# A change to a kernel

A Trainium2 kernel in raw Bass. Each change is traced through the code before it is run; then its result is given, and at the end why.

## The inputs

From the reference program:

~~~python
kernel_name = 'mk_seq_preln_d1_jaxref_r4_785af5'
~~~

The reference program's inputs, by name, type and shape:

~~~text
L0_attn_x: float32 [32, 512, 256]
L0_attn_Wq: float32 [256, 256]
L0_attn_Wk: float32 [256, 256]
L0_attn_Wv: float32 [256, 256]
L0_attn_Wu: float32 [256, 256]
L0_attn_bu: float32 [256]
L0_ffn_W_r: float32 [256, 256]
L0_ffn_W_k: float32 [256, 256]
L0_ffn_W_v: float32 [256, 256]
L0_ffn_mu_r: float32 [256]
L0_ffn_mu_k: float32 [256]
~~~

## The kernel

This version passes the check below. Parts that the changes do not touch are left out, as marked.

~~~python
from contextlib import ExitStack
import concourse.bass as bass
from concourse import mybir
ALU = mybir.AluOpType
ACT = mybir.ActivationFunctionType
AX = mybir.AxisListType
F32 = mybir.dt.float32
F32R = mybir.dt.float32r
BF16 = mybir.dt.bfloat16
P = 128
B, T, C = 32, 512, 256
H, D = 16, 16
HALF = D // 2
CB = C // P
TC = T // P
GH = 4
NG = H // GH
UNITS = NG * TC
SCORES = UNITS * GH
LEAD = 7
COPIES = 3
SROWS = COPIES * D
MROWS = 2
PAIRS = H // 2
VW = D + 1
SLOTS = 2
EPS = 1e-5
FIRST, LAST = -3, B + 1
LOOP_FROM, LOOP_PAIRS = 2, 13
CONSTS = 7
LOOP_TO = LOOP_FROM + 2 * LOOP_PAIRS
class Seq:
    def __init__(self, add, i=None):
        self.add, self.i = add, i
    def plus(self, d):
        return Seq(self.add + d, self.i)
    def active(self):
        return self.i is not None or 0 <= self.add < B
    def index(self, eng):
        return self.add if self.i is None else eng.snap(self.i * 2 + self.add)
    def has(self, per, n):
        return self.i is not None or per * self.add + n > 0
    def count(self, per, n):
        if self.i is None:
            return min(max(per * self.add + n, 0), per * B)
        assert per * self.add + n > 0
        return self.i * (2 * per) + (per * self.add + n)
def layer_kernel(nc, x, wq, wk, wv, wu, bu, w_r, w_k, w_v, mu_r, mu_k, cos_t, sin_t, out):
    scratch = nc.dram_tensor("parts_scratch", [2, 2, 2 * D, H * T], F32)
    with ExitStack() as ctx:
        def sb(name, shape, dt=F32):
            return ctx.enter_context(nc.sbuf_tensor(name, shape, dt))
        def sem(name):
            return ctx.enter_context(nc.semaphore(name))
        ident = sb("ident", [P, P])
        WEIGHTS = ("q", "k", "v", "u", "r", "fk", "fv")
        w_hi = {n: sb("w_hi_" + n, [P, CB, C], F32R) for n in WEIGHTS}
        w_lo = {n: sb("w_lo_" + n, [P, CB, C], F32R) for n in WEIGHTS}
        cos_sb = sb("cos_sb", [P, T])
        sin_sb = sb("sin_sb", [P, T])
        bu_sb = sb("bu_sb", [P, C])
        mhalf = sb("mhalf", [P, 2])
        mu_sb = sb("mu_sb", [P, 2, CB])
        q_st = [sb(f"q_st{n}", [P, PAIRS, T], F32R) for n in range(2)]
        k_st = [sb(f"k_st{n}", [P, PAIRS, T], F32R) for n in range(2)]
        v_ext = [sb(f"v_ext{n}", [P, TC, H * VW + 32 - VW]) for n in range(2)]
        probs = sb("probs", [P, SLOTS, GH, T])
        xn = sb("xn", [P, TC, C])
        xnT_hi = sb("xnT_hi", [P, CB, T], F32R)
        xnT_lo = sb("xnT_lo", [P, CB, T], F32R)
        stats1 = sb("stats1", [P, TC, 6])
        mv1 = sb("mv1", [P, TC, 2])
        rs1 = sb("rs1", [P, TC])
        nm1 = sb("nm1", [P, TC])
        ve1 = sb("ve1", [P, TC])
        mean1 = sb("mean1", [P, TC])
        rope_t = sb("rope_t", [P, 2, T])
        parts = sb("parts", [P, 2, 2, 2, T], F32R)
        rot = parts[:, :, 1, :, :].bitcast(F32)
        mx = sb("mx", [P, H * TC])
        mparts = sb("mparts", [GH * TC, MROWS, P], F32R)
        inv = sb("inv", [P, T // 32])
        attn = sb("attn", [P, T])
        attnT = sb("attnT", [P, CB, T])
        y = [sb(f"y{n}", [P, TC, C]) for n in range(2)]
        yn = sb("yn", [P, TC, C])
        ynT = sb("ynT", [P, CB, T + 1])
        sums = ynT[:, 0, 1:T + 1]
        stats2 = sb("stats2", [P, TC, 6])
        mv2 = sb("mv2", [P, TC, 2])
        rs2 = sb("rs2", [P, TC])
        nm2 = sb("nm2", [P, TC])
        ve2 = sb("ve2", [P, TC])
        mean2 = sb("mean2", [P, TC])
        mixT = yn[:, :, :].rearrange("p (o c) d -> p o (c d)", o=CB)
        xrT = sb("xrT", [P, CB, T])
        r_hi = sb("r_hi", [P, CB, T], F32R)
        r_lo = sb("r_lo", [P, CB, T], F32R)
        f_hi = sb("f_hi", [P, CB, T], F32R)
        f_lo = sb("f_lo", [P, CB, T], F32R)
        gate = sb("gate", [P, TC, C])
        st_ps = ctx.enter_context(nc.psum_tensor("st_ps", [P, 2, T], F32))
        s_ps = ctx.enter_context(nc.psum_tensor("s_ps", [P, 2, T], F32))
        pv_ps = ctx.enter_context(nc.psum_tensor("pv_ps", [P, 2, T], F32))
        d_ps = ctx.enter_context(nc.psum_tensor("d_ps", [P, 2, T], F32))
        w_qk_in, w_in, c_in, ident_ok, const_ok = sem("w_qk_in"), sem("w_in"), sem("c_in"), sem("ident_ok"), sem("const_ok")
        wT_ready, w_hi_done, wT_done = sem("wT_ready"), sem("w_hi_done"), sem("wT_done")
        x_in, xres_in, parts_out, stack_in = sem("x_in"), sem("xres_in"), sem("parts_out"), sem("stack_in")
        mrow_in, attn_in, out_stored = sem("mrow_in"), sem("attn_in"), sem("out_stored")
        st_ready, s_ready, pv_done = sem("st_ready"), sem("s_ready"), sem("pv_done")
        xT_ready, qk_ready, v_ready = sem("xT_ready"), sem("qk_ready"), sem("v_ready")
        mt_ready, wu_ready, yT_ready = sem("mt_ready"), sem("wu_ready"), sem("yT_ready")
        k_ready, r_ready, o_ready = sem("k_ready"), sem("r_ready"), sem("o_ready")
        exp_done, xn_done, xnT_done = sem("exp_done"), sem("xn_done"), sem("xnT_done")
        v_done, hi_done = sem("v_done"), sem("hi_done")
        yn_done, ynT_done = sem("yn_done"), sem("ynT_done")
        xnT_split = sem("xnT_split")
        r_hi_done, r_lo_done = sem("r_hi_done"), sem("r_lo_done")
        f_hi_done, f_lo_done = sem("f_hi_done"), sem("f_lo_done")
        a_hi_done, a_lo_done = sem("a_hi_done"), sem("a_lo_done")
        relu_done, tanh_done = sem("relu_done"), sem("tanh_done")
        max_done, msplit = sem("max_done"), sem("msplit")
        ln1_stat, ln2_stat = sem("ln1_stat"), sem("ln2_stat")
        ln1_scale, ln2_scale = sem("ln1_scale"), sem("ln2_scale")
        norm_step, attn_done = sem("norm_step"), sem("attn_done")
        res_done, gated = sem("res_done"), sem("gated")
        qk_done, rope_step = sem("qk_done"), sem("rope_step")
        sub2 = sem("sub2")
        bu_added, diff_done, shift_done = sem("bu_added"), sem("diff_done"), sem("shift_done")
        ksq_done, out_done = sem("ksq_done"), sem("out_done")
        dve_passed, sp_passed = sem("dve_passed"), sem("sp_passed")
        JOBS = [("O", -2, 1, gated, 2, 2), ("V", 1, 0, v_done, 2, 1), ("M", 0, 1, msplit, 8, 4),
                ("V", 1, 1, v_done, 2, 2), ("XT", 2, 0, xnT_split, 2, 1), ("XT", 2, 1, xnT_split, 2, 2),
                ("WU", -1, 0, res_done, 2, 1), ("WU", -1, 1, res_done, 2, 2), ("M", 0, 2, msplit, 8, 6),
                ("Q", 2, 0, qk_done, 4, 1), ("Q", 2, 1, qk_done, 4, 2),
                ("YT", -1, 0, ynT_done, 2, 1), ("YT", -1, 1, ynT_done, 2, 2),
                ("K", 2, 0, qk_done, 4, 3), ("M", 0, 3, msplit, 8, 8), ("K", 2, 1, qk_done, 4, 4),
                ("FK", -1, 0, relu_done, 2, 1), ("FK", -1, 1, relu_done, 2, 2),
                ("R", -1, 0, tanh_done, 2, 1), ("M", 1, 0, msplit, 8, 2), ("R", -1, 1, tanh_done, 2, 2),
                ("O", -1, 0, gated, 2, 1)]
        assert len(JOBS) % 2 == 0
        NUMBER = {(name, n): k for k, (name, _, n, *_) in enumerate(JOBS)}
        BANK = {job: k % 2 for job, k in NUMBER.items()}
        DENSE = ["O1", "V0", "V1", "XT", "WU0", "WU1", "Q0", "Q1", "YT", "K0", "K1", "FK0", "FK1", "R0", "R1", "O0"]
        MAX_T = {1: (0, 1), 5: (0, 2), 9: (0, 3), 13: (1, 0)}
        def bank_reader(b, n):
            while True:
                n -= 2
                if n < 0:
                    n += len(JOBS)
                    b = b.plus(-1)
                if b.i is None and b.add < FIRST:
                    return None
                _, d, _, done, per, k = JOBS[n]
                if b.plus(d).active():
                    return done, b.plus(d).count(per, k)
        def weight_bank(w):
            return (d_ps, st_ps, s_ps, pv_ps)[w // 2][:, w % 2, :]
        def steps(eng, body, first=FIRST):
            for b in range(first, LOOP_FROM):
                body(Seq(b), b % 2)
            with eng.Fori(0, LOOP_PAIRS) as i:
                for par in range(2):
                    body(Seq(LOOP_FROM + par, i), par)
            for b in range(LOOP_TO, LAST + 1):
                body(Seq(b), b % 2)
        def first(s):
            return s.i is None and s.add == 0
        def head_at(p):
            return PAIRS * (p % 2) + p // 2
        def row_max_at(b, u, j):
            n = GH * (u + LEAD) + j
            return (b, n) if n < SCORES else (b.plus(1), n - SCORES)
        def max_place(n):
            pair, half, qc = n // 8, 1 - n % 2, n % 8 // 2
            return half, pair, qc
        block = ctx.enter_context(nc.Block())
        @block.sync
        def _(sp):
            sp.dma_start(xn[:, :, :], x[0].rearrange("(c p) d -> p c d", p=P)).then_inc(x_in, 16)
            for w, src in enumerate((wq, wk, wv, wu, w_r, w_k, w_v)):
                dst, src = probs[:, w // GH, w % GH, :], src.rearrange("(o p) c -> p o c", p=P)
                if WEIGHTS[w] != "u":
                    sp.dma_start(dst.rearrange("p (o c) -> p o c", o=CB), src).then_inc(w_qk_in if w < 2 else w_in, 16)
                    continue
                for e in range(2):
                    for o in range(CB):
                        sp.dma_start(dst.rearrange("p (o i e c) -> p o i e c", o=CB, i=CB, e=2)[:, :, o, e, :],
                                     src.rearrange("p o (e i c) -> p o e i c", e=2, i=CB)[:, :, e, o, :]).then_inc(w_in, 16)
            sp.dma_start(cos_sb[:, :], cos_t).then_inc(c_in, 16)
            sp.dma_start(sin_sb[:, :], sin_t).then_inc(c_in, 16)
            sp.dma_start(bu_sb[:, :], bu.rearrange("(a c) -> a c", a=1).to_broadcast([P, C])).then_inc(c_in, 16)
            for n, mu in enumerate((mu_r, mu_k)):
                for o in range(CB):
                    sp.dma_start(mu_sb[:, n, o:o + 1],
                                 mu[o * P:(o + 1) * P].rearrange("(p a) -> p a", a=1)).then_inc(c_in, 16)
            def carry_wait(b):
                if b.i is not None:
                    sp.sem_inc(sp_passed, 1)
            def step(b, par):
                def store_out():
                    s = b.plus(-2)
                    if s.active():
                        n = s.index(sp)
                        sp.wait_ge(out_done, s.count(2, 2))
                        carry_wait(b)
                        sp.dma_start(out[n].rearrange("(c p) d -> p c d", p=P),
                                     gate[:, :, :]).then_inc(out_stored, 16)
                def load_stacks(go):
                    s = b.plus(1)
                    if not s.active():
                        return
                    if b.i is None and b.add <= 0:
                        sp.wait_ge(const_ok, 7)
                    if go == 0:
                        sp.wait_ge(parts_out, s.count(32, 32))
                        carry_wait(b)
                        if b.plus(-1).has(SCORES, SCORES):
                            sp.wait_ge(st_ready, b.plus(-1).count(SCORES, SCORES))
                    n = 1 - par
                    for half in range(2):
                        row, cols = 64 * half, slice(half * PAIRS * T, (half + 1) * PAIRS * T)
                        src_q, src_k = scratch[n, 0][:, cols], scratch[n, 1][:, cols]
                        twice = bass.AP(src_q.tensor, src_q.offset, [[H * T, D], [0, 2], [1, PAIRS * T]])
                        both = bass.AP(src_k.tensor, src_k.offset, [[H * T, D], [D * H * T, 2], [1, PAIRS * T]])
                        if go == 0:
                            pieces = ((q_st[n], row, 2 * D, twice), (k_st[n], row, 2 * D, both))
                        else:
                            pieces = ((q_st[n], row + 2 * D, D, src_q[D:2 * D]), (k_st[n], row + 2 * D, D, src_k[0:D]))
                        for dst, at, count, src in pieces:
                            sp.dma_start(dst[at:at + count, :, :].bitcast(F32).rearrange("p h t -> p (h t)"),
                                         src).then_inc(stack_in, 16)
                def move_attn(s, g):
                    if not s.active():
                        return
                    sp.wait_ge(attn_done, s.count(4, g + 1))
                    carry_wait(b)
                    if g == 0:
                        if s.plus(-1).has(2, 2):
                            sp.wait_ge(wu_ready, s.plus(-1).count(2, 2))
                    for j in range(GH):
                        row = P * (g // 2) + 64 * (j % 2) + D * (2 * (g % 2) + j // 2)
                        sp.dma_start(attnT[row % P:row % P + D, row // P, :],
                                     attn[32 * j:32 * j + D, :]).then_inc(attn_in, 16)
                def move_max(s, g):
                    if not s.active():
                        return
                    sp.wait_ge(msplit, s.count(8, 2 * g + 2))
                    dst = q_st[(s.add) % 2]
                    for half in range(2):
                        for m in range(MROWS):
                            row = 64 * half + SROWS + m
                            sp.dma_start(dst[row:row + 1, 2 * g:2 * g + 2, :].bitcast(F32)
                                         .rearrange("p h (c t) -> p (h c) t", c=TC),
                                         mparts[half * 2 * TC:(half + 1) * 2 * TC, m, :].bitcast(F32)).then_inc(mrow_in, 16)
                def load_residual():
                    if b.active():
                        n = b.index(sp)
                        if b.plus(-2).has(2, 2):
                            sp.wait_ge(out_done, b.plus(-2).count(2, 2))
                        carry_wait(b)
                        sp.dma_start(y[par][:, :, :], x[n].rearrange("(c p) d -> p c d", p=P)).then_inc(xres_in, 16)
                def load_x():
                    s = b.plus(3)
                    if s.active():
                        n = s.index(sp)
                        sp.wait_ge(xT_ready, b.plus(2).count(2, 2))
                        carry_wait(b)
                        sp.dma_start(xn[:, :, :], x[n].rearrange("(c p) d -> p c d", p=P)).then_inc(x_in, 16)
                def store_parts(s, half, t):
                    if s.active():
                        sp.wait_ge(sub2, s.count(2, t + 1))
                        carry_wait(b)
                        if s.plus(-2).has(128, 128):
                            sp.wait_ge(stack_in, s.plus(-2).count(128, 128))
                        sp.dma_start(scratch[half, t].rearrange("(k r i) (h c) -> (i h) (k r) c", k=2, r=2, h=H),
                                     parts[:, t, :, :, :].bitcast(F32).rearrange("p k r c -> p (k r) c")).then_inc(parts_out, 16)
                move_attn(b.plus(-1), 3)
                move_max(b, 1)
                store_out()
                store_parts(b.plus(1), 1 - par, 1)
                load_stacks(0)
                move_max(b, 2)
                load_stacks(1)
                load_x()
                move_attn(b, 0)
                load_residual()
                move_max(b, 3)
                move_attn(b, 1)
                move_max(b.plus(1), 0)
                move_attn(b, 2)
                store_parts(b.plus(2), par, 0)
            steps(sp, step, FIRST + 1)
            sp.wait_ge(out_stored, 16 * B)
        @block.gpsimd
        def _(pool):
            nc.gpsimd.memset(ident[:, :], 0.0).then_inc(ident_ok, 1)
            pool.wait_ge(ident_ok, 1)
            nc.gpsimd.affine_select(out=ident[:, :], in_=ident[:, :], compare_op=ALU.not_equal, fill=1.0, base=0,
                                    pattern=[[-1, P]], channel_multiplier=1).then_inc(ident_ok, 1)
            pool.wait_ge(ident_ok, 2)
            nc.gpsimd.memset(mhalf[:, :], -0.5).then_inc(const_ok, 1)
            pool.wait_ge(const_ok, 1)
            def step(b, par):
                def finish():
                    s = b.plus(-2)
                    if s.active():
                        for n in range(2):
                            pool.wait_ge(gated, s.count(2, n + 1))
                            t = gate[:, 2 * n:2 * n + 2, :]
                            nc.gpsimd.tensor_tensor(t, t, y[par][:, 2 * n:2 * n + 2, :], ALU.add).then_inc(out_done, 1)
                def add_bu():
                    s = b.plus(-1)
                    if s.active():
                        pool.wait_ge(xres_in, s.count(16, 16))
                        nc.gpsimd.tensor_tensor(y[1 - par][:, :, :], y[1 - par][:, :, :],
                                                bu_sb[:, :].rearrange("p (a c) -> p a c", a=1)
                                                .to_broadcast([P, TC, C]), ALU.add).then_inc(bu_added, 1)
                def rope_mults(t, r):
                    s = b.plus(2)
                    if s.active() and not first(s):
                        k = 6 * t + 2 * r
                        pool.wait_ge(qk_done, s.count(4, 2 * t + r + 1))
                        if r == 0:
                            if s.plus(-1).has(32, 32):
                                pool.wait_ge(parts_out, s.plus(-1).count(32, 32))
                            nc.gpsimd.tensor_tensor(rot[:, t, 1, :], rope_t[:, 0, :], sin_sb[:, :],
                                                    ALU.mult).then_inc(rope_step, 1)
                            nc.gpsimd.tensor_tensor(rot[:, t, 0, :], rope_t[:, 0, :], cos_sb[:, :],
                                                    ALU.mult).then_inc(rope_step, 1)
                        else:
                            pool.wait_ge(rope_step, s.count(12, k))
                            nc.gpsimd.tensor_tensor(rope_t[:, 0, :], rope_t[:, 1, :], cos_sb[:, :],
                                                    ALU.mult).then_inc(rope_step, 1)
                            pool.wait_ge(rope_step, s.count(12, k + 1))
                            nc.gpsimd.tensor_tensor(rope_t[:, 1, :], rope_t[:, 1, :], sin_sb[:, :],
                                                    ALU.mult).then_inc(rope_step, 1)
                def rope_sums(t):
                    s = b.plus(2)
                    if s.active() and not first(s):
                        pool.wait_ge(rope_step, s.count(12, 6 * t + 3))
                        nc.gpsimd.tensor_tensor(rot[:, t, 1, :], rot[:, t, 1, :], rope_t[:, 0, :],
                                                ALU.add).then_inc(rope_step, 1)
                        pool.wait_ge(rope_step, s.count(12, 6 * t + 4))
                        nc.gpsimd.tensor_tensor(rot[:, t, 0, :], rot[:, t, 0, :], rope_t[:, 1, :],
                                                ALU.subtract).then_inc(rope_step, 1)
                def low_parts(t):
                    s = b.plus(2)
                    if s.active() and not first(s):
                        pool.wait_ge(hi_done, s.count(2, t + 1))
                        nc.gpsimd.tensor_tensor(parts[:, t, 1, :, :], rot[:, t, :, :], parts[:, t, 0, :, :],
                                                ALU.subtract).then_inc(sub2, 1)
                def difference(o):
                    s = b.plus(-1)
                    if s.active():
                        pool.wait_ge(ynT_done, s.count(2, o + 1))
                        if s.plus(-1).has(2, o + 1):
                            pool.wait_ge(r_lo_done, s.plus(-1).count(2, o + 1))
                        nc.gpsimd.tensor_tensor(xrT[:, o, :], ynT[:, o, 1:T + 1], ynT[:, o, 0:T],
                                                ALU.subtract).then_inc(diff_done, 1)
                def low_r(o):
                    s = b.plus(-1)
                    if s.active():
                        pool.wait_ge(r_hi_done, s.count(2, o + 1))
                        nc.gpsimd.tensor_tensor(r_lo[:, o, :], xrT[:, o, :], r_hi[:, o, :],
                                                ALU.subtract).then_inc(r_lo_done, 1)
                def low_a(o):
                    s = b.plus(-1)
                    if s.active():
                        pool.wait_ge(a_hi_done, s.count(2, o + 1))
                        nc.gpsimd.tensor_tensor(f_lo[:, o, :], attnT[:, o, :], f_hi[:, o, :],
                                                ALU.subtract).then_inc(a_lo_done, 1)
                def low_f(k, o):
                    s = b.plus(-1)
                    if s.active():
                        pool.wait_ge(f_hi_done, s.count(4, 2 * k + o + 1))
                        nc.gpsimd.tensor_tensor(f_lo[:, o, :], mixT[:, o, :], f_hi[:, o, :],
                                                ALU.subtract).then_inc(f_lo_done, 1)
                def scales(s, n, stat, scale, ve, mean, rs, nm):
                    if s.active():
                        a, z = 2 * n, 2 * n + 2
                        pool.wait_ge(stat, s.count(6, 3 * n + 3))
                        nc.gpsimd.tensor_tensor(rs[:, a:z], ve[:, a:z], mhalf[:, :], ALU.pow).then_inc(scale, 1)
                        pool.wait_ge(scale, s.count(4, 2 * n + 1))
                        nc.gpsimd.tensor_tensor(nm[:, a:z], mean[:, a:z], rs[:, a:z], ALU.mult).then_inc(scale, 1)
                def square(o):
                    s = b.plus(-1)
                    if s.active():
                        pool.wait_ge(relu_done, s.count(2, o + 1))
                        nc.gpsimd.tensor_tensor(mixT[:, o, :], mixT[:, o, :], mixT[:, o, :], ALU.mult).then_inc(ksq_done, 1)
# ... lines 391 to 417 left out
            for n in range(2):
                pool.wait_ge(const_ok, 3 * n + 1)
                nc.gpsimd.memset(v_ext[n][:, :, :], 1.0).then_inc(const_ok, 1)
                for half in range(2):
                    pool.wait_ge(const_ok, 3 * n + 2 + half)
                    nc.gpsimd.memset(k_st[n][64 * half + 32:64 * half + 64, :, :].bitcast(F32), 1.0).then_inc(const_ok, 1)
            pool.wait_ge(const_ok, 7)
            nc.gpsimd.memset(ynT[:, :, 0:1], 0.0).then_inc(const_ok, 1)
# ... lines 426 to 429 left out
        def _(act):
            def step(b, par):
                def v_evac(n):
                    s = b.plus(1)
                    if s.active():
                        act.wait_ge(v_ready, s.count(2, n + 1))
                        if b.plus(-1).has(UNITS, UNITS):
                            act.wait_ge(pv_done, b.plus(-1).count(UNITS, UNITS))
                        nc.scalar.activation(
                            v_ext[1 - par][:, 2 * n:2 * n + 2, 0:H * VW].rearrange("p c (h d) -> p c h d", h=H)[:, :, :, 0:D],
                            d_ps[:, BANK["V", n], :].rearrange("p (c h d) -> p c h d", c=2, h=H), ACT.Copy).then_inc(v_done, 1)
                def xT_evac(n):
                    s = b.plus(2)
                    if s.active():
                        act.wait_ge(xT_ready, s.count(2, n + 1))
                        if s.plus(-1).has(2, 2):
                            act.wait_ge(v_ready, s.plus(-1).count(2, 2))
                        nc.scalar.activation(xnT_hi[:, n, :], d_ps[:, BANK["XT", n], :], ACT.Copy).then_inc(xnT_done, 1)
                def yT_evac(n):
                    s = b.plus(-1)
                    if s.active():
                        act.wait_ge(yT_ready, s.count(2, n + 1))
                        if s.plus(-1).has(4, 4):
                            act.wait_ge(shift_done, s.plus(-1).count(4, 4))
                        if b.has(NG, 1):
                            act.wait_ge(attn_done, b.count(NG, 1))
                        nc.scalar.activation(ynT[:, n, 1:T + 1], d_ps[:, BANK["YT", n], :], ACT.Copy).then_inc(ynT_done, 1)
                def norm1(c):
                    s = b.plus(2)
                    if s.active():
                        act.wait_ge(ln1_scale, s.count(4, 2 * (c // 2) + 2))
                        nc.scalar.activation(xn[:, c, :], xn[:, c, :], ACT.Identity, scale=rs1[:, c:c + 1],
                                             bias=nm1[:, c:c + 1]).then_inc(xn_done, 1)
                def norm2(n):
                    s = b.plus(-1)
                    if s.active():
                        act.wait_ge(ln2_scale, s.count(4, 2 * n + 2))
                        if s.plus(-1).has(4, 4):
                            act.wait_ge(f_lo_done, s.plus(-1).count(4, 4))
                        for c in (2 * n, 2 * n + 1):
                            nc.scalar.activation(yn[:, c, :], y[1 - par][:, c, :], ACT.Identity, scale=rs2[:, c:c + 1],
                                                 bias=nm2[:, c:c + 1]).then_inc(yn_done, 1)
                def qk_evac(t, r):
                    s = b.plus(2)
                    if s.active():
                        act.wait_ge(qk_ready, s.count(4, 2 * t + r + 1))
                        if s.has(12, 6 * t):
                            act.wait_ge(rope_step, s.count(12, 6 * t))
                        nc.scalar.activation(rope_t[:, r, :], d_ps[:, BANK["QK"[t], r], :],
                                             ACT.Copy).then_inc(qk_done, 1)
                def high(t):
                    s = b.plus(2)
                    if s.active():
                        act.wait_ge(rope_step, s.count(12, 6 * t + 6))
                        nc.scalar.activation(parts[:, t, 0, :, :], rot[:, t, :, :], ACT.Copy).then_inc(hi_done, 1)
                def relu(n):
                    s = b.plus(-1)
                    if s.active():
                        act.wait_ge(k_ready, s.count(2, n + 1))
                        act.wait_ge(f_lo_done, s.count(4, n + 1))
                        nc.scalar.activation(mixT[:, n, :], d_ps[:, BANK["FK", n], :], ACT.Relu).then_inc(relu_done, 1)
                def high_r(o):
                    s = b.plus(-1)
                    if s.active():
                        act.wait_ge(shift_done, s.count(4, 3 + o))
                        if s.plus(-1).has(2, 2):
                            act.wait_ge(r_ready, s.plus(-1).count(2, 2))
                        nc.scalar.activation(r_hi[:, o, :], xrT[:, o, :], ACT.Copy).then_inc(r_hi_done, 1)
                def high_a(o):
                    s = b.plus(-1)
                    if s.active():
                        act.wait_ge(attn_in, s.count(64 * NG, 64 * 2 * (o + 1)))
                        if s.plus(-1).has(2, 2):
                            act.wait_ge(o_ready, s.plus(-1).count(2, 2))
                        nc.scalar.activation(f_hi[:, o, :], attnT[:, o, :], ACT.Copy).then_inc(a_hi_done, 1)
                def high_f(k, o):
                    s = b.plus(-1)
                    if not s.active():
                        return
                    if k == 0:
                        act.wait_ge(shift_done, s.count(4, 1 + o))
                        act.wait_ge(wu_ready, s.count(2, 2))
                    else:
                        act.wait_ge(ksq_done, s.count(2, o + 1))
                        act.wait_ge(k_ready, s.count(2, 2))
                    nc.scalar.activation(f_hi[:, o, :], mixT[:, o, :], ACT.Copy).then_inc(f_hi_done, 1)
                def tanh(n):
                    s = b.plus(-1)
                    if s.active():
                        act.wait_ge(r_ready, s.count(2, n + 1))
                        if s.has(16, 0):
                            act.wait_ge(out_stored, s.count(16, 0))
                        nc.scalar.activation(gate[:, 2 * n:2 * n + 2, :].rearrange("p c d -> p (c d)"),
                                             d_ps[:, BANK["R", n], :], ACT.Tanh, scale=0.5).then_inc(tanh_done, 1)
# ... lines 524 to 535 left out
                for u in range(UNITS):
                    for j in range(GH):
                        if b.active():
                            n = GH * u + j
                            act.wait_ge(st_ready, b.count(SCORES, n + 1))
                            if j == 0:
                                if b.has(UNITS, u - SLOTS + 1):
# ... lines 543 to 549 left out
        def _(dve):
            def turned_weight(w, name):
                dve.wait_ge(wT_ready, w + 1)
                src = weight_bank(w).rearrange("p (o i c) -> p o i c", o=CB, i=CB)
                scale = 0.5 if name == "fv" else 1.0
                def places(tile):
                    for o in range(CB):
                        for i in range(CB):
                            if name in ("q", "k"):
                                yield (src[:, o, i, :].rearrange("p (h i r) -> p r i h", i=HALF, r=2),
                                       tile[:, i, :].rearrange("p (r i h) -> p r i h", r=2, h=H)[:, :, :, o * 8:o * 8 + 8])
                            else:
                                yield src[:, o, i, :], tile[:, i, o * P:(o + 1) * P]
                for block, dst in places(w_hi[name]):
                    nc.vector.tensor_scalar(dst, block, scale, None, ALU.mult).then_inc(w_hi_done, 1)
                dve.wait_ge(w_hi_done, 4 * w + 4)
                for (block, dst), (_, high) in zip(places(w_lo[name]), places(w_hi[name])):
                    for r in range(2) if name in ("q", "k") else (slice(None),):
                        ins = nc.vector.scalar_tensor_tensor(out=dst[:, r], in0=block[:, r], scalar=scale,
                                                             in1=high[:, r], op0=ALU.mult, op1=ALU.subtract)
                ins.then_inc(wT_done, 1)
            def step(b, par):
                def row_max(u, qc):
                    s, n = row_max_at(b, u, qc)
                    if s.active():
                        half, pair, chunk = max_place(n)
                        col = GH * TC * (pair // 2) + 2 * TC * half + TC * (pair % 2) + chunk
                        dve.wait_ge(s_ready, s.count(SCORES, n + 1))
                        nc.vector.tensor_reduce(mx[:, col:col + 1], s_ps[:, n % 2, :], AX.X, ALU.max).then_inc(max_done, 1)
                def split_max(s, g, half):
# ... lines 580 to 582 left out
                    if half == 0:
# ... lines 584 to 586 left out
                        nc.vector.tensor_scalar(mparts[:, 0, :], m, -1.0, None, ALU.mult).then_inc(msplit, 1)
                    else:
                        dve.wait_ge(msplit, s.count(8, 2 * g + 1))
                        nc.vector.scalar_tensor_tensor(out=mparts[:, 1, :], in0=m, scalar=-1.0, in1=mparts[:, 0, :],
                                                       op0=ALU.mult, op1=ALU.subtract).then_inc(msplit, 1)
                def normalise(s, g, stage):
# ... lines 593 to 602 left out
                    elif stage == 1:
# ... lines 604 to 606 left out
                        nc.vector.tensor_tensor(blocks[:, :, 0:D], blocks[:, :, 0:D],
                                                inv[:, :].rearrange("p (k r) -> p k r", r=1)
                                                .to_broadcast([P, T // 32, D]), ALU.mult).then_inc(norm_step, 1)
                    else:
                        dve.wait_ge(norm_step, s.count(3 * NG, 3 * g + 3))
                        if s.has(64 * NG, 64 * g):
                            dve.wait_ge(attn_in, s.count(64 * NG, 64 * g))
                        nc.vector.transpose(attn[:, :], sums).then_inc(attn_done, 1)
                def residual(n):
                    s = b.plus(-1)
                    if not s.active():
                        return
                    if n == 0:
                        dve.wait_ge(bu_added, s.count(1, 1))
                    dve.wait_ge(wu_ready, s.count(2, n + 1))
                    t = y[1 - par][:, 2 * n:2 * n + 2, :].rearrange("p c d -> p (c d)")
                    nc.vector.tensor_tensor(t, d_ps[:, BANK["WU", n], :], t, ALU.add).then_inc(res_done, 1)
                def layer_stats(s, n, stage, done, src, stats, mv, ve, nm, used):
                    a, z = 2 * n, 2 * n + 2
                    chunks, per, k = range(a, z), 6, 3 * n
                    if stage == 0:
                        for c in chunks:
                            ins = nc.vector.bn_stats(stats[:, c, :], src[:, c, :])
                        ins.then_inc(done, 1)
                        return
# ... lines 632 to 641 left out
                def stats1_of(n, stage):
                    s = b.plus(3)
                    if s.active():
                        if stage == 0:
                            dve.wait_ge(x_in, s.count(16, 16))
                        layer_stats(s, n, stage, ln1_stat, xn, stats1, mv1, ve1, mean1, xn_done)
                def stats2_of(n, stage):
                    s = b.plus(-1)
                    if s.active():
                        if stage == 0:
                            dve.wait_ge(res_done, s.count(2, n + 1))
                        layer_stats(s, n, stage, ln2_stat, y[1 - par], stats2, mv2, ve2, mean2, yn_done)
                def split_xnT(n):
                    s = b.plus(2)
                    if s.active():
                        dve.wait_ge(xnT_done, s.count(2, n + 1))
                        nc.vector.tensor_tensor(xnT_lo[:, n, :], d_ps[:, BANK["XT", n], :], xnT_hi[:, n, :],
                                                ALU.subtract).then_inc(xnT_split, 1)
                def shift(n, o):
                    s = b.plus(-1)
                    if not s.active():
                        return
                    if n == 1:
                        dve.wait_ge(diff_done, s.count(2, o + 1))
                        dve.wait_ge(yT_ready, s.count(2, 2))
                    dst = (xrT, mixT)[n]
                    nc.vector.scalar_tensor_tensor(out=dst[:, o, :], in0=xrT[:, o, :], in1=ynT[:, o, 0:T],
                                                   scalar=mu_sb[:, n, o:o + 1], op0=ALU.mult,
                                                   op1=ALU.add).then_inc(shift_done, 1)
                def gate_v(s, n):
                    if s.active():
                        dve.wait_ge(o_ready, s.count(2, n + 1))
                        dve.wait_ge(tanh_done, s.count(2, n + 1))
                        t = gate[:, 2 * n:2 * n + 2, :].rearrange("p c d -> p (c d)")
                        nc.vector.scalar_tensor_tensor(out=t, in0=t, scalar=1.0, in1=d_ps[:, BANK["O", n], :],
                                                       op0=ALU.add, op1=ALU.mult).then_inc(gated, 1)
# ... lines 678 to 693 left out
                def first_low(t):
                    if not first(b.plus(2)):
                        return
                    dve.wait_ge(hi_done, t + 1)
                    nc.vector.tensor_tensor(parts[:, t, 1, :, :], rot[:, t, :, :], parts[:, t, 0, :, :],
                                            ALU.subtract).then_inc(sub2, 1)
                prev, nxt = b.plus(-1), b.plus(1)
                extras = {(0, 0): [(gate_v, b.plus(-2), 0)], (0, 3): [(gate_v, b.plus(-2), 1)],
                          (1, 0): [(normalise, prev, 3, 0)], (1, 1): [(normalise, prev, 3, 1)],
                          (1, 3): [(normalise, prev, 3, 2)],
                          (2, 1): [(split_max, b, 1, 0)], (2, 2): [(split_max, b, 1, 1)],
                          (3, 3): [(split_xnT, 0)], (4, 0): [(split_xnT, 1)], (4, 3): [(residual, 0)],
                          (5, 0): [(stats2_of, 0, 0)], (5, 1): [(stats2_of, 0, 1)], (5, 3): [(residual, 1)],
                          (6, 0): [(split_max, b, 2, 0)], (6, 1): [(split_max, b, 2, 1)],
                          (6, 2): [(stats2_of, 1, 0)], (6, 3): [(stats2_of, 1, 1)],
                          (7, 0): [(normalise, b, 0, 0)], (7, 1): [(normalise, b, 0, 1)],
                          (7, 3): [(normalise, b, 0, 2)],
                          (8, 3): [(stats1_of, 0, 0)], (9, 1): [(stats1_of, 0, 1)],
                          (9, 3): [(shift, 1, 0), (shift, 1, 1)],
                          (10, 1): [(split_max, b, 3, 0)], (10, 2): [(split_max, b, 3, 1)],
                          (10, 3): [(shift, 0, 0)], (11, 2): [(shift, 0, 1)],
                          (12, 0): [(normalise, b, 1, 0)], (12, 1): [(normalise, b, 1, 1)],
                          (12, 3): [(normalise, b, 1, 2)],
                          (13, 3): [(stats1_of, 1, 0)], (14, 0): [(stats1_of, 1, 1)],
                          (14, 1): [(split_max, nxt, 0, 0)], (14, 2): [(split_max, nxt, 0, 1)],
                          (15, 0): [(normalise, b, 2, 0)], (15, 1): [(normalise, b, 2, 1)],
                          (15, 3): [(normalise, b, 2, 2)]}
                if first(b.plus(2)):
                    extras[5, 0] = [(first_rope, 0), (first_rope, 1), (first_low, 0)]
                    extras[7, 3] = extras.pop((8, 3)) + extras.pop((9, 1)) + extras.pop((13, 3)) + extras.pop((14, 0))
                    extras[8, 0] = [(first_low, 1)]
                for u in range(UNITS):
                    for qc in range(TC):
                        row_max(u, qc)
                        for f, *args in extras.get((u, qc), []):
                            f(*args)
            step(Seq(FIRST), FIRST % 2)
            for w in range(4):
                turned_weight(w, WEIGHTS[w])
            dve.wait_ge(c_in, 16 * CONSTS)
            step(Seq(FIRST + 1), (FIRST + 1) % 2)
            for w in range(4, 7):
                turned_weight(w, WEIGHTS[w])
            steps(dve, step, FIRST + 2)
        @block.tensor
        def _(pe):
            pe.wait_ge(ident_ok, 2)
            pe.wait_ge(w_qk_in, 16 * 2)
            for w in range(7):
                if w == 2:
                    pe.wait_ge(w_in, 16 * 8)
                src = probs[:, w // GH, w % GH, :].rearrange("p (o c) -> p o c", o=CB)
                for o in range(CB):
                    for i in range(CB):
                        ins = nc.tensor.transpose(weight_bank(w)[:, (o * CB + i) * P:(o * CB + i + 1) * P],
                                                  src[:, o, i * P:(i + 1) * P], ident[:, :])
                ins.then_inc(wT_ready, 1)
            pe.wait_ge(wT_done, 2)
            def step(b, par):
                def score_T(u, j):
                    if not b.active():
                        return
                    g, c = divmod(u, TC)
                    n, p = GH * u + j, GH * g + j
                    row, slot = 64 * (p % 2), p // 2
                    if c == 0 and j == 0:
                        pe.wait_ge(mrow_in, b.count(64 * NG, 64 * (g + 1)))
                    if b.has(SCORES, n - 1):
                        pe.wait_ge(exp_done, b.count(SCORES, n - 1))
                    nc.tensor.matmul(st_ps[:, n % 2, :],
                                     k_st[par][row:row + SROWS + MROWS, slot, c * P:(c + 1) * P],
                                     q_st[par][row:row + SROWS + MROWS, slot, :], start=True, stop=True).then_inc(st_ready, 1)
                def score(u, j):
                    s, n = row_max_at(b, u, j)
                    if not s.active():
                        return
                    half, slot, qc = max_place(n)
                    row, at = 64 * half, s.add % 2
                    if n == 0:
                        pe.wait_ge(stack_in, s.count(128, 128))
                        if first(s):
                            pe.wait_ge(wT_done, 7)
                    if s.has(SCORES, n - 1):
                        pe.wait_ge(max_done, s.count(SCORES, n - 1))
                    nc.tensor.matmul(s_ps[:, n % 2, :], q_st[at][row:row + SROWS, slot, qc * P:(qc + 1) * P],
                                     k_st[at][row:row + SROWS, slot, :], start=True, stop=True).then_inc(s_ready, 1)
                def values(s, half, u):
                    if not s.active():
                        return
                    g, c = divmod(u, TC)
                    pe.wait_ge(exp_done, s.count(SCORES, GH * (u + 1)))
                    if u == 0:
                        pe.wait_ge(v_done, s.count(2, 2))
                    if c == 0 and s.has(3 * NG, 3 * g - 5):
                        pe.wait_ge(norm_step, s.count(3 * NG, 3 * g - 5))
                    for j in range(GH):
                        h = head_at(GH * g + j)
                        ins = nc.tensor.matmul(pv_ps[32 * j:32 * j + 32, g % 2, :], v_ext[half][:, c, VW * h:VW * h + 32],
                                               probs[:, u % SLOTS, j, :], start=(c == 0), stop=(c == TC - 1))
                    ins.then_inc(pv_done, 1)
                def open_bank(name, n):
                    free = bank_reader(b, NUMBER[name, n])
                    if free is not None:
                        pe.wait_ge(free[0], free[1])
                    return d_ps[:, BANK[name, n], :]
                def row_max_T(s, g):
                    if not s.active():
                        return
                    pe.wait_ge(max_done, s.count(SCORES, GH * TC * (g + 1)))
                    w = GH * TC
                    bank = open_bank("M", g)
                    nc.tensor.transpose(bank[0:w, 0:P], mx[:, g * w:(g + 1) * w], ident[:, :]).then_inc(mt_ready, 1)
                def turn(s, name, n, src, src_done, done):
                    if not s.active():
                        return
                    bank = open_bank(name, n)
                    pe.wait_ge(src_done, s.count(4, 4))
                    for c in range(TC):
                        ins = nc.tensor.transpose(bank[:, c * P:(c + 1) * P], src[:, c, n * P:(n + 1) * P], ident[:, :])
                    ins.then_inc(done, 1)
                def products(bank, w, x, first, last):
                    for k, (a, z) in enumerate(((0, 0), (0, 1), (1, 0))):
                        ins = nc.tensor.matmul(bank, w[a], x[z], start=first and k == 0, stop=last and k == 2)
                    return ins
                def channel_rows(s, name, n, i, w, src, src_done, per, k, done):
                    if not s.active():
                        return
                    bank = open_bank(name, n) if i == 0 else d_ps[:, BANK[name, n], :]
                    if i == 0:
                        pe.wait_ge(src_done, s.count(per, k))
                    ins = products(bank, [t[:, i, n * P:(n + 1) * P] for t in w], [t[:, i, :] for t in src],
                                   i == 0, i == CB - 1)
                    if i == CB - 1:
                        ins.then_inc(done, 1)
                def token_rows(s, name, n, m, w, src, src_done, per, k, done):
                    if not s.active():
                        return
                    bank = open_bank(name, n) if m == 0 else d_ps[:, BANK[name, n], :]
                    if m == 0:
                        pe.wait_ge(src_done, s.count(per, k))
                    c = 2 * n + m
                    for i in range(CB):
                        out_half = bank[:, m * C:(m + 1) * C]
                        ins = products(out_half, [t[:, i, c * P:(c + 1) * P] for t in src],
                                       [t[:, i, :] for t in w], i == 0, i == CB - 1)
                    if m == 1:
                        ins.then_inc(done, 1)
                def weight(name):
                    return w_hi[name], w_lo[name]
                def dense(u, half):
                    name = DENSE[u]
                    prev = b.plus(-1)
                    if name == "XT":
                        turn(b.plus(2), "XT", half, xn, xn_done, xT_ready)
                    elif name == "YT":
# ... lines 849 to 861 left out
                    elif name[:-1] == "O":
                        token_rows(b.plus(-2) if name == "O1" else prev, "O", int(name[-1]), half, weight("fv"), (f_hi, f_lo), f_lo_done, 4, 4, o_ready)
                for u in range(UNITS):
                    for j in range(GH):
# ... lines 866 to 870 left out
                    if u == 0:
                        values(b.plus(-1), 1 - par, UNITS - 1)
                    else:
                        values(b, par, u - 1)
                    if u in MAX_T:
                        d, g = MAX_T[u]
                        row_max_T(b.plus(d), g)
            for b in range(FIRST, -1):
                step(Seq(b), b % 2)
            pe.wait_ge(wT_done, 4)
            pe.wait_ge(const_ok, 8)
            steps(pe, step, -1)
_INS = ["L0_attn_x", "L0_attn_Wq", "L0_attn_Wk", "L0_attn_Wv", "L0_attn_Wu", "L0_attn_bu",
        "L0_ffn_W_r", "L0_ffn_W_k", "L0_ffn_W_v", "L0_ffn_mu_r", "L0_ffn_mu_k"]
def kernel(**inputs):
# ... lines 886 to 888 left out
    half = C // 2
# ... lines 890 to 895 left out
    for name, a in [(n, inputs[n]) for n in _INS] + list(tables.items()):
        a = np.ascontiguousarray(a)
        arrays[f"in_{name}_dram"] = a
        args.append(nc.dram_tensor(f"in_{name}_dram", a.shape, mybir.dt.from_np(a.dtype), kind="ExternalInput").ap())
    args.append(nc.dram_tensor("out_0_dram", (B, T, C), F32, kind="ExternalOutput").ap())
# ... lines 901 to 904 left out
~~~

## The check

Each version is built for the chip and then run in the instruction-level simulator with its race detector on. The run must end, and the outputs must be finite and agree with the reference within bounds. A version can fail by a data race, a semaphore race, a deadlock, NaN or inf, wrong values, a read of memory that it has not written, or a refusal by the build. The simulator fills memory that was never written with NaN and refuses most reads of bytes that still belong to an earlier tile.

## Change 1, to the kernel above

~~~diff
--- before.py
+++ after.py
@@ -105,7 +105,7 @@
         d_ps = ctx.enter_context(nc.psum_tensor("d_ps", [P, 2, T], F32))
         w_qk_in, w_in, c_in, ident_ok, const_ok = sem("w_qk_in"), sem("w_in"), sem("c_in"), sem("ident_ok"), sem("const_ok")
         wT_ready, w_hi_done, wT_done = sem("wT_ready"), sem("w_hi_done"), sem("wT_done")
-        x_in, xres_in, parts_out, stack_in = sem("x_in"), sem("xres_in"), sem("parts_out"), sem("stack_in")
+        x_in, xres_in, parts_out, stack_in, stack2_in = sem("x_in"), sem("xres_in"), sem("parts_out"), sem("stack_in"), sem("stack2_in")
         mrow_in, attn_in, out_stored = sem("mrow_in"), sem("attn_in"), sem("out_stored")
         st_ready, s_ready, pv_done = sem("st_ready"), sem("s_ready"), sem("pv_done")
         xT_ready, qk_ready, v_ready = sem("xT_ready"), sem("qk_ready"), sem("v_ready")
@@ -217,19 +217,17 @@
                         carry_wait(b)
                         if b.plus(-1).has(SCORES, SCORES):
                             sp.wait_ge(st_ready, b.plus(-1).count(SCORES, SCORES))
-                    n = 1 - par
+                    n, slots = 1 - par, slice(go * PAIRS // 2, (go + 1) * PAIRS // 2)
                     for half in range(2):
-                        row, cols = 64 * half, slice(half * PAIRS * T, (half + 1) * PAIRS * T)
-                        src_q, src_k = scratch[n, 0][:, cols], scratch[n, 1][:, cols]
-                        twice = bass.AP(src_q.tensor, src_q.offset, [[H * T, D], [0, 2], [1, PAIRS * T]])
-                        both = bass.AP(src_k.tensor, src_k.offset, [[H * T, D], [D * H * T, 2], [1, PAIRS * T]])
-                        if go == 0:
-                            pieces = ((q_st[n], row, 2 * D, twice), (k_st[n], row, 2 * D, both))
-                        else:
-                            pieces = ((q_st[n], row + 2 * D, D, src_q[D:2 * D]), (k_st[n], row + 2 * D, D, src_k[0:D]))
-                        for dst, at, count, src in pieces:
-                            sp.dma_start(dst[at:at + count, :, :].bitcast(F32).rearrange("p h t -> p (h t)"),
-                                         src).then_inc(stack_in, 16)
+                        row, at = 64 * half, (2 * half + go) * PAIRS // 2 * T
+                        src_q, src_k = [scratch[n, t][:, at:at + PAIRS // 2 * T] for t in range(2)]
+                        twice = bass.AP(src_q.tensor, src_q.offset, [[H * T, D], [0, 2], [1, PAIRS // 2 * T]])
+                        both = bass.AP(src_k.tensor, src_k.offset, [[H * T, D], [D * H * T, 2], [1, PAIRS // 2 * T]])
+                        for dst, at, count, src in ((q_st[n], row, 2 * D, twice), (k_st[n], row, 2 * D, both),
+                                                    (q_st[n], row + 2 * D, D, src_q[D:2 * D]),
+                                                    (k_st[n], row + 2 * D, D, src_k[0:D])):
+                            sp.dma_start(dst[at:at + count, slots, :].bitcast(F32).rearrange("p h t -> p (h t)"),
+                                         src).then_inc((stack_in, stack2_in)[go], 16)
                 def move_attn(s, g):
                     if not s.active():
                         return
@@ -273,6 +271,7 @@
                         carry_wait(b)
                         if s.plus(-2).has(128, 128):
                             sp.wait_ge(stack_in, s.plus(-2).count(128, 128))
+                            sp.wait_ge(stack2_in, s.plus(-2).count(128, 128))
                         sp.dma_start(scratch[half, t].rearrange("(k r i) (h c) -> (i h) (k r) c", k=2, r=2, h=H),
                                      parts[:, t, :, :, :].bitcast(F32).rearrange("p k r c -> p (k r) c")).then_inc(parts_out, 16)
                 move_attn(b.plus(-1), 3)
@@ -773,6 +772,8 @@
                         pe.wait_ge(stack_in, s.count(128, 128))
                         if first(s):
                             pe.wait_ge(wT_done, 7)
+                    if n == SCORES // 2:
+                        pe.wait_ge(stack2_in, s.count(128, 128))
                     if s.has(SCORES, n - 1):
                         pe.wait_ge(max_done, s.count(SCORES, n - 1))
                     nc.tensor.matmul(s_ps[:, n % 2, :], q_st[at][row:row + SROWS, slot, qc * P:(qc + 1) * P],
~~~

### Trace

1. The diff, hunk by hunk.
 - Semaphores: one new name, `stack2_in`.
 - `load_stacks`: the split between `go` 0 and 1 moves from row copies to slots. It touches `q_st`, `k_st`, the `scratch` column ranges, and which semaphore each DMA raises.
 - `store_parts`: a second wait, on `stack2_in`, before `scratch[half, t]` is overwritten.
 - `score`: a wait on `stack2_in` at `n == SCORES // 2`.

2. Index arithmetic. PAIRS = 8, T = 512, D = 16, H = 16. For `go` 0, `slots` is 0:4; for `go` 1 it is 4:8. `at = (2 * half + go) * PAIRS // 2 * T` gives 0, 2048, 4096, 6144 for (half, go) = (0,0), (0,1), (1,0), (1,1). The old half 0 covered columns 0..4095 into slots 0..7, so slot 4 came from column 2048. The new (0,1) piece puts column 2048 in slot 4, and half 1 begins at 4096 as before. The four ranges tile all 8192 columns.

3. Does the inner loop variable `at` spoil the outer one? The inner `for dst, at, count, src` rebinds `at`. The list comprehension and both `bass.AP` calls are evaluated before that, and the next `half` recomputes `at`. The value is never stale.

4. Shapes. `twice` is [16][2][2048] = 65536 elements. The destination is 32 partitions by 4 * 512 = 65536, and its 4 slots are contiguous, so `p h t -> p (h t)` merges. `both` steps D * H * T to the low rows as before. The third pieces are 16 rows by 2048 on both sides. SBUF partitions come only from dim 0 of the destination. Rows row..row+47 of each half are filled: q as (hi, hi) interleaved then lo, k as (hi, lo) interleaved then hi. The row content is unchanged, so the products are unchanged.

5. Counts. Each `go` issues 2 halves * 4 pieces = 8 DMAs, 8 * 16 = 128. So `stack_in` rises by 128 per sequence from `go` 0, and `stack2_in` by 128 from `go` 1. The old `stack_in` total was 4 + 4 DMAs = 128. Every `count(128, 128)` is therefore right for both names. The largest value is 4096.

6. Which scores read which slots? SCORES = 64. `max_place(n)` gives slot n // 8, so n = 0..31 read slots 0..3 and n = 32 is the first to read slot 4. `score` numbers run from GH * (u + 7) + j: step b does n = 28..63 at u = 0..8, and n = 0..27 of b+1 at u = 9..15. n = 0 waits `stack_in`. At u = 1, j = 0, n = 4 * 8 = 32, and PE waits `stack2_in`. It is hit once per sequence, for sequence 0 in step 0 and for a looped one with i * 256 added. Slots 4..7 are never touched by `score` before it.

7. Does `score_T` read slots 4..7 before that wait? Its slot is p // 2 with p = GH * g + j; g = 0 gives 0, 1 and g = 1 gives 2, 3. Slot 4 appears at g = 2, u = 8. The lines that order calls within a unit are left out, but any order leaves u = 8 after u = 1 in PE's stream, so the wait has passed. Rows 48 and 49 are covered by `mrow_in` as before, and the stack DMAs do not write them.

8. While `go` 1 is still writing slots 4..7 of sequence b+1, PE reads slots 0..3 of the same buffer. The byte ranges per partition are 0..8191 against 8192..16383, so nothing overlaps.

9. Overwriting old data: `go` 0 of b+1 overwrites sequence b-1's buffer after `st_ready` reaches b-1's count(64, 64). All scores of b-1 ended at u = 8 of step b-1, before its last `score_T`, and the Trainium skill's TensorE page has matmuls completing in program order. `go` 1 follows on SP, which has already passed that wait. The third copy of k now lands earlier, in `go` 0, over partitions that Pool set to 1.0. `sp.wait_ge(const_ok, 7)` stands ahead of both `go` branches, and count 7 is reached after both buffers' memsets (1 + 3 + 3).

10. Can increments of b+1 meet a wait meant for b? The DMA page of the skill warns about two in-flight DMAs sharing a semaphore, so on each one b+1's increments must not be able to meet a wait meant for b.
 - `stack_in`: `go` 0 of b+1 follows `st_ready` for b-1. PE reached that after its n = 0 wait for b at u = 9 of step b-1. For b = 0 there is no such wait, but `move_max(b, 1)` precedes it and waits msplit 4, which needs scores of sequence 0 done. Ordered.
 - `stack2_in`: PE waits for b only in step b, u = 1, later than the old wait. Could SP issue `go` 1 of b+1 before this? The SP order is `load_stacks(0)`, `move_max(b, 2)`, `load_stacks(1)`. `move_max(b, 2)` waits `msplit` count(8, 6). The third group of increments comes from `split_max` g = 2, a job fed by `row_max_T`, which waits `max_done` 16 * 3 = 48. Maxima 33..48 need scores n = 32..47, which PE issues after the `stack2_in` wait. So all 128 of b have landed before the first of b+1 is issued. The printed lines of `split_max` omit its wait on the transpose, but the M job table pairs g = 2 with msplit 6.

11. `store_parts`. At the end of step b, s = b+2 overwrites `scratch[par, 0]`, last read by the loads of b made in step b-1. It waits both semaphores to 128 * (b+1). Both were already known to be complete by step 10, so b+1's increments cannot stand in for them. In step b the call for (b+1, t = 1) waits on b-1, older still. For s - 2 = -1, `has` gives 0 > 0, false, and neither wait is issued, which fits an untouched scratch. In the loop two register-valued waits now stand next to each other before the DMA. PE's `values` and `score` place waits side by side too, so the form is usable; the Trainium skill does not say anything against it on SP.

12. Does `go` 1 read complete scratch data? `go` 0 waited `parts_out` count(32, 32) on the same SP stream, and no `store_parts` lies between the two calls.

13. Deadlock. PE at u = 9 of step b needs only `go` 0 of b+1, which needs less than before. The n = 32 wait in step b+1 needs `go` 1 of step b, which needs msplit 6 of b: the transpose at PE u = 5 and DVE at (6, 1). All of that lies before step b+1. At the start, step -1 has `move_max` inactive and loads sequence 0 unhindered. SP's new wait in `store_parts` is already met. No cycle forms.

14. Weighing. The riskiest new access is the reuse of `stack2_in` and slots 4..7 with PE's wait moved to n = 32; `move_max(b, 2)` with its msplit 6 wait closes it. Values, ranges and counts agree with the old data layout. No fault was found, so the version is forecast to pass.

Verdict before the run: it passes the check (chance of passing: 93 in 100).

### Result

The version passed the check.

## Why change 1 passed

A near version failed with a semaphore race:

~~~text
SemaphoreRace: PE (I-6516) waits for semaphore $111 stack_in >= 128, which can be met by SP (I-78) (incremented it to 16), SP (I-79) (incremented it to 32), SP (I-80) (incremented it to 48), SP (I-81) (incremented it to 64), SP (I-82) (incremented it to 80), SP (I-83) (incremented it to 96), SP (I-84) (incremented it to 112), SP (I-85) (incremented it to 128) and also by SP (I-84) (incremented it to 112), SP (I-85) (incremented it to 128), SP (I-87) (incremented it to 144), SP (I-88) (incremented it to 160), SP (I-89) (incremented it to 176), SP (I-90) (incremented it to 192), SP (I-91) (incremented it to 208), SP (I-92) (incremented it to 224): on hardware the wait may pass after either.
~~~

From that version to this one (the hunks that bear on the fault; one other is left out):

~~~diff
--- before.py
+++ after.py
@@ -106,5 +106,5 @@
         w_qk_in, w_in, c_in, ident_ok, const_ok = sem("w_qk_in"), sem("w_in"), sem("c_in"), sem("ident_ok"), sem("const_ok")
         wT_ready, w_hi_done, wT_done = sem("wT_ready"), sem("w_hi_done"), sem("wT_done")
-        x_in, xres_in, parts_out, stack_in = sem("x_in"), sem("xres_in"), sem("parts_out"), sem("stack_in")
+        x_in, xres_in, parts_out, stack_in, stack2_in = sem("x_in"), sem("xres_in"), sem("parts_out"), sem("stack_in"), sem("stack2_in")
         mrow_in, attn_in, out_stored = sem("mrow_in"), sem("attn_in"), sem("out_stored")
         st_ready, s_ready, pv_done = sem("st_ready"), sem("s_ready"), sem("pv_done")
@@ -228,5 +228,5 @@
                                                     (k_st[n], row + 2 * D, D, src_k[0:D])):
                             sp.dma_start(dst[at:at + count, slots, :].bitcast(F32).rearrange("p h t -> p (h t)"),
-                                         src).then_inc(stack_in, 16)
+                                         src).then_inc((stack_in, stack2_in)[go], 16)
                 def move_attn(s, g):
                     if not s.active():
@@ -769,9 +770,9 @@
                     row, at = 64 * half, s.add % 2
                     if n == 0:
-                        pe.wait_ge(stack_in, s.count(256, 128))
+                        pe.wait_ge(stack_in, s.count(128, 128))
                         if first(s):
                             pe.wait_ge(wT_done, 7)
                     if n == SCORES // 2:
-                        pe.wait_ge(stack_in, s.count(256, 256))
+                        pe.wait_ge(stack2_in, s.count(128, 128))
                     if s.has(SCORES, n - 1):
                         pe.wait_ge(max_done, s.count(SCORES, n - 1))
~~~

The change moves PE's first wait to half of a sequence's loads. At `n == 0` PE needs only the eight DMAs of `go` 0. SP issues the eight of `go` 1 with no wait on PE for sequence 0, since `move_max(b, 2)` between the calls is inactive in step -1.

The line that keeps this right is `then_inc((stack_in, stack2_in)[go], 16)`: `stack_in` 128 can then be met only by 8 * 16 from `go` 0.

The near version raised `stack_in` for both and waited `s.count(256, 128)`. Its message shows the wait for 128 met by I-78 to I-85, or also with increments of I-87 to I-92, likely `go` 1 pieces, which carry the count to 224. The DMA page of the skill states the rule: with DMAs in flight on one semaphore, later completions can fill the count before earlier data has landed. On a chip PE could read unlanded rows of slots 0..3 (not run). The kernel before the change shared one semaphore but waited for the full 128, so every increment was needed.

Reuse across sequences holds too: `move_max(b, 2)` waits `s.count(8, 6)`, which needs maxima 33..48, hence PE past its `stack2_in` wait at n = 32.

The trace in hindsight. The forecast was right, and step 10 decided it by asking which later increments could meet each wait. It argued only about increments of sequence b+1. The nearer risk, `go` 1 of the same sequence against the wait at n = 0, is closed by step 5's split of the counts, but no step names it.

Step 13 is false in "step -1 has `move_max` inactive": `move_max(b.plus(1), 0)` serves sequence 0 there and is active. It stands after both `load_stacks` calls, so the loads are still unhindered.

Steps 7 and 10 rested partly on left-out lines (the order of calls in PE's unit, and the wait in `split_max`). The pass settles both doubts for the checker.

To carry over. When a batch of DMAs is split so that a consumer waits for the first part only, check whether the second part can be in flight on the same semaphore before the first has landed. If it can, a partial threshold proves nothing about the first part, and each part needs its own semaphore or an order before the second is issued.
